# Conditioned Mamba block: layer norm, convolution, selective scan and gated output projection

A Trainium2 kernel in raw Bass, and a series of changes to it. Each change is traced through the code, then its result is given.

The kernel takes the batch two sequences at a time, and each group passes through steps c = 0 to 7, one per 128-channel chunk of the inner dimension. `over_groups` prints the first two and last two groups separately and runs the rest in a `Fori` loop, two groups per trip. PE does the transposes, projections and state sums in eight PSUM banks; the scalar engine does modulation, exponentials and logarithms; the vector engine does the statistics, convolution taps, clamps and scans; the pool engine does products and the residual; the sync engine moves data. Each step of group g also prepares part of group g + 1, with two-deep buffers indexed by the parity of the group or chunk. Counting semaphores alone order the engines: each producer adds to its count, and `need` makes a consumer wait for a threshold computed from g, c and e.

## The inputs

The reference program's inputs, by name, type and shape:

~~~text
x: float32 [64, 128, 512]
cond_2048: float32 [64, 1024]
L0_cond_ln_g: float32 [512]
L0_cond_ln_b: float32 [512]
L0_cond_ada_w: float32 [1536, 1024]
L0_cond_ada_b: float32 [1536]
L0_cond_in_proj_w: float32 [2048, 512]
L0_cond_conv_w: float32 [1024, 4]
L0_cond_conv_b: float32 [1024]
L0_cond_x_proj_w: float32 [96, 1024]
L0_cond_dt_proj_w: float32 [1024, 64]
L0_cond_dt_proj_b: float32 [1024]
L0_cond_A_log: float32 [1024, 16]
L0_cond_D_param: float32 [1024]
L0_cond_out_proj_w: float32 [512, 1024]
~~~

## The kernel

This version passes the check below.

~~~python
from contextlib import ExitStack
import concourse.bass as bass
from concourse import mybir
P = 128
def mamba_block(nc, x, c_t, ln_g, ln_b, ada_wt, ada_b_col, ada_b_gate, in_wt, conv_w, conv_b, xproj_wt, dt_wt,
                dt_b, a_log, d_param, out_wt, eye, out):
    F32 = mybir.dt.float32
    ACT = mybir.ActivationFunctionType
    ALU = mybir.AluOpType
    B, S, D = x.shape
    DI = in_wt.shape[1] // 2
    RB = xproj_wt.shape[2]
    R = dt_wt.shape[0]
    N = (RB - R) // 2
    TAPS = conv_w.shape[2]
    KC = c_t.shape[0]
    BG = 2
    G = B // BG
    T = BG * S
    KD = D // P
    NC = DI // P
    HN = N // 2
    U = HN * T
    NH = 4
    EPS = 1e-5
    SILU_LOW = -40.0
    SOFTPLUS_HIGH = 30.0
    FRONT = {0: (0, 1), 1: (2, 3), 2: (4, 5), 3: (6, 7)}
    bc_dram = nc.dram_tensor("bc_rows", (2, 2 * N, T), F32, kind="Internal").ap()
    gate_dram = nc.dram_tensor("gate_rows", (B, D), F32, kind="Internal").ap()
    x_g = x.rearrange("(g b) t d -> g t b d", b=BG)
    out_g = out.rearrange("(g b) t d -> g t b d", b=BG)
    ctx = ExitStack()
    with ctx:
        def sb(name, shape):
            return ctx.enter_context(nc.sbuf_tensor(name, shape, F32))
        def sem(name):
            return ctx.enter_context(nc.semaphore(name))
        w_in = sb("w_in", [P, KD, 2 * DI])
        w_out = sb("w_out", [P, NC, D])
        w_x = sb("w_x", [P, NC, RB])
        w_dt = sb("w_dt", [P, DI])
        a_neg = sb("a_neg", [P, NC, N])
        cw = sb("cw", [P, NC, TAPS])
        cb = sb("cb", [P, NC])
        dtb = sb("dtb", [P, NC])
        dpar = sb("dpar", [P, NC])
        lng = sb("lng", [P, KD])
        lnb = sb("lnb", [P, KD])
        adb = sb("adb", [P, 2 * KD])
        ident = sb("ident", [P, P])
        eps_t = sb("eps_t", [P, 1])
        mod_a = sb("mod_a", [P, KD, B])
        mod_b = sb("mod_b", [P, KD, B])
        x_ln = sb("x_ln", [P, BG, D])
        st6 = sb("st6", [P, BG, 6])
        mv = sb("mv", [P, BG, 2])
        rstd = sb("rstd", [P, BG])
        xn = sb("xn", [P, 2, KD, T])
        acc = sb("acc", [P, 2, T])
        sig_u = sb("sig_u", [P, 2, T])
        u = sb("u", [P, 2, NC, T])
        xdbl = sb("xdbl", [P, 2, T])
        b_bc = sb("b_bc", [P, N, T])
        c_bc = sb("c_bc", [P, N, T])
        sp = sb("sp", [P, T])
        dt = sb("dt", [P, 2, T])
        xdt = sb("xdt", [P, 2, T])
        z_c = sb("z_c", [P, 2, T])
        sig_z = sb("sig_z", [P, 2, T])
        dec = sb("dec", [P, 2, HN, BG, S])
        h = sb("h", [P, NH, U])
        x_res = sb("x_res", [P, BG, D])
        gate = sb("gate", [P, BG, D])
        og = sb("og", [P, BG, D])
        pb = [ctx.enter_context(nc.psum_tensor(f"pb{i}", [P, 512], F32)) for i in range(8)]
        ps_in = pb[0:2]
        ps_dt = pb[2][:, 0:T]
        ps_z = pb[3][:, 0:T]
        ps_y = pb[4:6]
        ps_o = pb[6:8]
        ps_x = pb[7]
        b_flat = b_bc[:, :, :].rearrange("p n t -> p (n t)")
        c_flat = c_bc[:, :, :].rearrange("p n t -> p (n t)")
        h_flat = h[:, :, :].rearrange("p a n -> p (a n)")
        dec_flat = dec[:, :, :, :, :].rearrange("p a n b t -> p (a n b t)")
        ada_w = [flat[:, j * 3 * D:(j + 1) * 3 * D]
                 for flat in (b_flat, h_flat, dec_flat) for j in range(flat.shape[1] // (3 * D))][0:KC]
        used = [0]
        def lend(rows, n):
            used[0] += n
            return c_flat[0:rows, used[0] - n:used[0]]
        cond, cond_s = lend(P, KC * B), lend(P, KC * B)
        gate_bias, gate_rows = lend(B, D), lend(B, D)
        mod_t = lend(P, KD * B).rearrange("p (k b) -> p k b", k=KD)
        s_cond = sem("cond_loaded")
        s_small = sem("small_loaded")
        s_ada = sem("ada_loaded")
        s_wts = sem("weights_loaded")
        s_gb = sem("gate_bias_loaded")
        s_zeroed = sem("zeroed")
        s_eps = sem("eps_ready")
        s_cmin = sem("cond_clamped")
        s_csig = sem("cond_sigmoid_part")
        s_csilu = sem("cond_silu")
        s_ada_mm = sem("ada_products")
        s_gate_row = sem("gate_row_ready")
        s_gate_st = sem("gate_rows_stored")
        s_adb1 = sem("scale_bias_plus_one")
        s_modt = sem("mod_b_part")
        s_mod = sem("mod_ready")
        s_aexp = sem("a_exp")
        s_aneg = sem("a_neg_ready")
        s_xl = sem("x_loaded")
        s_st = sem("stats_taken")
        s_var = sem("var_ready")
        s_lnv = sem("ln_var")
        s_rstd = sem("rstd_ready")
        s_xhat = sem("xhat_ready")
        s_tr = sem("xhat_transposed")
        s_xn = sem("xn_ready")
        s_xin = sem("in_proj_x")
        s_acc = sem("conv_started")
        s_tap = sem("conv_tap")
        s_conv = sem("conv_ready")
        s_sgu = sem("sigmoid_u_part")
        s_sigu = sem("sigmoid_u")
        s_u = sem("u_ready")
        s_xp = sem("x_proj")
        s_xd = sem("xdbl_ready")
        s_bcst = sem("bc_rows_stored")
        s_bl = [sem(f"b_loaded{k}") for k in range(2)]
        s_cl = [sem(f"c_loaded{k}") for k in range(2)]
        s_dtp = sem("dt_proj")
        s_q = sem("softplus_clamped")
        s_e = sem("softplus_exp")
        s_l = sem("softplus_log")
        s_dt = sem("dt_ready")
        s_xdt = sem("xdt_ready")
        s_dec = sem("decay_ready")
        s_dbu = sem("input_term_ready")
        s_scan = sem("states_ready")
        s_hc = sem("weighted_states_ready")
        s_y = sem("y_unit_summed")
        s_z = sem("in_proj_z")
        s_zc = sem("z_clamped")
        s_sgz = sem("sigmoid_z_part")
        s_sigz = sem("sigmoid_z")
        s_w = sem("silu_z")
        s_yd = sem("y_with_skip")
        s_yz = sem("gated_y_ready")
        s_gl = sem("gate_loaded")
        s_xrl = sem("x_res_loaded")
        s_oc = sem("out_proj_chunk")
        s_og = sem("gated_out")
        s_res = sem("result_ready")
        s_out = sem("result_stored")
        def need(eng, s, v):
            if not (isinstance(v, int) and v <= 0):
                eng.wait_ge(s, v)
        def more(g):
            return min(g, G) if isinstance(g, int) else g
        def exists(g):
            return not (isinstance(g, int) and g >= G)
        def later(g, c, k):
            return g + (c + k) // NC, (c + k) // NC, (c + k) % NC
        def over_groups(eng, step):
            for g in (0, 1):
                for c in range(NC):
                    step(g, g % 2, c)
            with eng.Fori(1, G // 2 - 1) as i:
                for half in (0, 1):
                    for c in range(NC):
                        step(2 * i + half, half, c)
            for g in (G - 2, G - 1):
                for c in range(NC):
                    step(g, g % 2, c)
        block = ctx.enter_context(nc.Block())
        @block.sync
        def _(eng):
            def load_x(g):
                eng.dma_start(x_ln[:, :, :], x_g[g]).then_inc(s_xl, 16)
            def store_bc(g, par):
                need(eng, s_xd, g + 1)
                eng.dma_start(bc_dram[par], xdbl[R:RB, par, :]).then_inc(s_bcst, 16)
                eng.wait_ge(s_bcst, 16 * (g + 1))
            def spread(dst, par, row, done):
                rows = bc_dram[par, row:row + HN, :].rearrange("n t -> (n t)")[None, :]
                eng.dma_start(dst.rearrange("p n t -> p (n t)"), rows.to_broadcast([P, U])).then_inc(done, 16)
            def load_b(par, k):
                spread(b_bc[:, k * HN:(k + 1) * HN, :], par, k * HN, s_bl[k])
            def load_c(par, k):
                spread(c_bc[:, k * HN:(k + 1) * HN, :], par, N + k * HN, s_cl[k])
            def load_out_operands(g):
                eng.dma_start(x_res[:, :, :], x_g[g]).then_inc(s_xrl, 16)
                rows = gate_g[g][None, :]
                eng.dma_start(gate[:, :, :].rearrange("p b d -> p (b d)"),
                              rows.to_broadcast([P, BG * D])).then_inc(s_gl, 16)
            def store_out(g):
                need(eng, s_res, BG * (g + 1))
                eng.dma_start(out_g[g], x_res[:, :, :]).then_inc(s_out, 16)
                need(eng, s_out, 16 * (g + 1))
            gate_g = gate_dram.rearrange("(g b) d -> g (b d)", b=BG)
            eng.dma_start(cond, c_t.rearrange("k p b -> p k b")).then_inc(s_cond, 16)
            load_x(0)
            small = [(ident[:, :], eye), (a_neg[:, :, :], a_log), (cw[:, :, :], conv_w), (cb[:, :], conv_b),
                     (dtb[:, :], dt_b), (dpar[:, :], d_param), (lng[:, :], ln_g), (lnb[:, :], ln_b),
                     (adb[:, :], ada_b_col), (w_x[:, :, :], xproj_wt.rearrange("k p r -> p k r")),
                     (w_dt[0:R, :], dt_wt)]
            assert len(small) == SMALL
            for dst, src in small:
                eng.dma_start(dst, src).then_inc(s_small, 16)
            eng.dma_start(gate_bias, ada_b_gate.to_broadcast([B, D])).then_inc(s_gb, 16)
            for k in range(KC):
                eng.dma_start(ada_w[k], ada_wt[k]).then_inc(s_ada, 16)
            eng.dma_start(w_in[:, :, :], in_wt.rearrange("(k p) e -> p k e", p=P)).then_inc(s_wts, 16)
            eng.dma_start(w_out[:, :, :], out_wt.rearrange("(k p) e -> p k e", p=P)).then_inc(s_wts, 16)
            eng.wait_ge(s_gate_row, 1)
            eng.dma_start(gate_dram, gate_rows).then_inc(s_gate_st, 16)
            eng.wait_ge(s_gate_st, 16)
            eng.wait_ge(s_mod, 2)
            eng.wait_ge(s_tr, KD)
            load_x(1)
            store_bc(0, 0)
            for k in range(2):
                load_b(0, k)
                load_c(0, k)
            load_out_operands(0)
            def step(g, par, c):
                if c == 0 and exists(g + 2):
                    need(eng, s_tr, KD * (g + 2))
                    load_x(g + 2)
                if c == 3 and not (isinstance(g, int) and g == 0):
                    store_out(g - 1)
                    need(eng, s_og, BG * g)
                    load_out_operands(g)
                if c == 6 and exists(g + 1):
                    store_bc(g + 1, 1 - par)
                if c == 7 and exists(g + 1):
                    for k in range(2):
                        need(eng, s_dbu, 2 * (NC * g + c) + k + 1)
                        load_b(1 - par, k)
                        need(eng, s_hc, 2 * (NC * g + c) + k + 1)
                        load_c(1 - par, k)
            over_groups(eng, step)
            store_out(G - 1)
        @block.tensor
        def _(pe):
            def transposes(g):
                need(pe, s_xhat, BG * (g + 1))
                need(pe, s_conv, NC * g)
                for k in range(KD):
                    for b in range(BG):
                        last = nc.tensor.transpose(ps_in[k // 2][:, (k % 2) * T + b * S:(k % 2) * T + (b + 1) * S],
                                                   x_ln[:, b, k * P:(k + 1) * P], ident[:, :])
                    last.then_inc(s_tr, 1)
            def in_proj_x(g, par, e):
                if e == 0:
                    need(pe, s_xn, BG * KD * (g + 1))
                if e >= 2:
                    need(pe, s_conv, NC * g + e - 1)
                for k in range(KD):
                    last = nc.tensor.matmul(ps_in[e % 2][:, 0:T], w_in[:, k, e * P:(e + 1) * P], xn[:, par, k, :],
                                            start=(k == 0), stop=(k == KD - 1))
                last.then_inc(s_xin, 1)
            def x_proj(g, par, e):
                need(pe, s_u, NC * g + e + 1)
                if e == 0:
                    need(pe, s_og, BG * (g - 1))
                last = nc.tensor.matmul(ps_x[0:RB, 0:T], w_x[:, e, :], u[:, par, e, :],
                                        start=(e == 0), stop=(e == NC - 1))
                if e == NC - 1:
                    last.then_inc(s_xp, 1)
            def dt_proj(g, par, c):
                if c == 0:
                    need(pe, s_xd, g + 1)
                need(pe, s_dt, NC * g + c)
                nc.tensor.matmul(ps_dt, w_dt[:, c * P:(c + 1) * P], xdbl[:, par, :],
                                 start=True, stop=True).then_inc(s_dtp, 1)
            def in_proj_z(g, par, c):
                need(pe, s_zc, NC * g + c)
                for k in range(KD):
                    last = nc.tensor.matmul(ps_z, w_in[:, k, DI + c * P:DI + (c + 1) * P], xn[:, par, k, :],
                                            start=(k == 0), stop=(k == KD - 1))
                last.then_inc(s_z, 1)
            def sum_states(g, c, k):
                need(pe, s_hc, 2 * (NC * g + c) + k + 1)
                if k == 0:
                    need(pe, s_yd, NC * g + c - 1)
                for n in range(HN):
                    last = nc.tensor.matmul(ps_y[c % 2][:, 0:T], ident[:, :],
                                            h[:, (2 * c + k) % NH, n * T:(n + 1) * T],
                                            start=(k == 0 and n == 0), stop=(k == 1 and n == HN - 1))
                last.then_inc(s_y, 1)
            def out_proj(g, par):
                need(pe, s_yz, NC * (g + 1))
                need(pe, s_og, BG * g)
                need(pe, s_xd, more(g + 2))
                for c in range(NC):
                    for b in range(BG):
                        last = nc.tensor.matmul(ps_o[b][:, 0:D], u[:, par, c, b * S:(b + 1) * S], w_out[:, c, :],
                                                start=(c == 0), stop=(c == NC - 1))
                    last.then_inc(s_oc, 1)
            pe.wait_ge(s_csilu, 1)
            pe.wait_ge(s_ada, 16 * KC)
            for m in range(2 * KD):
                for k in range(KC):
                    last = nc.tensor.matmul(ps_in[0][:, m * B:(m + 1) * B], ada_w[k][:, m * P:(m + 1) * P],
                                            cond_s[:, k * B:(k + 1) * B], start=(k == 0), stop=(k == KC - 1))
            last.then_inc(s_ada_mm, 1)
            for k in range(KC):
                last = nc.tensor.matmul(ps_o[0][0:B, 0:D], cond_s[:, k * B:(k + 1) * B],
                                        ada_w[k][:, 2 * D:3 * D], start=(k == 0), stop=(k == KC - 1))
            last.then_inc(s_ada_mm, 1)
            pe.wait_ge(s_small, 16 * SMALL)
            pe.wait_ge(s_mod, 2)
            transposes(0)
            pe.wait_ge(s_wts, 32)
            for e in range(NC):
                in_proj_x(0, 0, e)
                if e:
                    x_proj(0, 0, e - 1)
            x_proj(0, 0, NC - 1)
            pe.wait_ge(s_zeroed, 1)
            dt_proj(0, 0, 0)
            in_proj_z(0, 0, 0)
            transposes(1)
            dt_proj(0, 0, 1)
            pe.wait_ge(s_gate_row, 1)
            def step(g, par, c):
                if exists(g + 1):
                    for e in FRONT.get(c - 2, ()):
                        x_proj(g + 1, 1 - par, e)
                    for e in FRONT.get(c, ()):
                        in_proj_x(g + 1, 1 - par, e)
                g2, flip, c2 = later(g, c, 2)
                if exists(g2):
                    dt_proj(g2, par ^ flip, c2)
                sum_states(g, c, 0)
                g1, flip, c1 = later(g, c, 1)
                if exists(g1):
                    in_proj_z(g1, par ^ flip, c1)
                if c == 7 and exists(g + 2):
                    transposes(g + 2)
                sum_states(g, c, 1)
                if c == 0 and not (isinstance(g, int) and g == 0):
                    out_proj(g - 1, 1 - par)
            over_groups(pe, step)
            out_proj(G - 1, 1)
        @block.scalar
        def _(act):
            def sigmoid(src, dst, part, done, count):
                nc.scalar.activation(dst, src, ACT.Exp, scale=-1.0).then_inc(part, 1)
                need(act, part, 2 * count + 1)
                nc.scalar.activation(dst, dst, ACT.Ln, bias=1.0).then_inc(part, 1)
                need(act, part, 2 * count + 2)
                nc.scalar.activation(dst, dst, ACT.Exp, scale=-1.0).then_inc(done, 1)
            def rstd_of(g):
                need(act, s_var, g + 1)
                nc.scalar.activation(rstd[:, :], mv[:, :, 1], ACT.Ln, bias=eps_t[:, 0:1]).then_inc(s_lnv, 1)
                need(act, s_lnv, g + 1)
                nc.scalar.activation(rstd[:, :], rstd[:, :], ACT.Exp, scale=-0.5).then_inc(s_rstd, 1)
            def modulate(g, par):
                need(act, s_z, NC * (g - 1))
                for k in range(KD):
                    need(act, s_tr, KD * g + k // 2 * 2 + 2)
                    for b in range(BG):
                        nc.scalar.activation(
                            xn[:, par, k, b * S:(b + 1) * S],
                            ps_in[k // 2][:, (k % 2) * T + b * S:(k % 2) * T + (b + 1) * S], ACT.Identity,
                            scale=mod_col(mod_a, k, g, b), bias=mod_col(mod_b, k, g, b)).then_inc(s_xn, 1)
            def mod_col(mod, k, g, b):
                return mod[:, k, bass.ds(g * BG + b, 1)]
            def start_conv(g, e):
                need(act, s_xin, NC * g + e + 1)
                need(act, s_u, NC * g + e - 1)
                nc.scalar.activation(acc[:, e % 2, :], ps_in[e % 2][:, 0:T], ACT.Identity,
                                     scale=cw[:, e, TAPS - 1:TAPS], bias=cb[:, e:e + 1]).then_inc(s_acc, 1)
            def sigmoid_u(g, e):
                need(act, s_conv, NC * g + e + 1)
                sigmoid(acc[:, e % 2, :], sig_u[:, e % 2, :], s_sgu, s_sigu, NC * g + e)
            def xdbl_out(g, par):
                need(act, s_xp, g + 1)
                need(act, s_bcst, 16 * (g - 1))
                need(act, s_dtp, NC * (g - 1))
                nc.scalar.activation(xdbl[0:RB, par, :], ps_x[0:RB, 0:T], ACT.Copy).then_inc(s_xd, 1)
            def softplus(g, c):
                s = NC * g + c
                need(act, s_q, s + 1)
                nc.scalar.activation(sp[:, :], sp[:, :], ACT.Exp).then_inc(s_e, 1)
                need(act, s_e, s + 1)
                nc.scalar.activation(sp[:, :], sp[:, :], ACT.Ln, bias=1.0).then_inc(s_l, 1)
            def decays(g, c, k):
                s = NC * g + c
                need(act, s_dt, s + 1)
                need(act, s_scan, 2 * s + k - 1)
                for n in range(HN):
                    last = nc.scalar.activation(
                        dec[:, k, n, :, 1:S], dt[:, c % 2, :].rearrange("p (b t) -> p b t", b=BG)[:, :, 1:S],
                        ACT.Exp, scale=a_neg[:, c, k * HN + n:k * HN + n + 1])
                last.then_inc(s_dec, 1)
            def sigmoid_of_z(g, c):
                s = NC * g + c
                need(act, s_zc, s + 1)
                need(act, s_yz, s - 1)
                sigmoid(z_c[:, c % 2, :], sig_z[:, c % 2, :], s_sgz, s_sigz, s)
            nc.scalar.preload_act_table_set("natural_log_exp_and_others")
            act.wait_ge(s_cmin, 1)
            sigmoid(cond, cond_s, s_csig, s_csig, 0)
            act.wait_ge(s_small, 16 * SMALL)
            nc.scalar.activation(a_neg[:, :, :], a_neg[:, :, :], ACT.Exp).then_inc(s_aexp, 1)
            act.wait_ge(s_aexp, 1)
            nc.scalar.activation(a_neg[:, :, :], a_neg[:, :, :], ACT.Copy, scale=-1.0).then_inc(s_aneg, 1)
            act.wait_ge(s_eps, 1)
            rstd_of(0)
            act.wait_ge(s_mod, 2)
            modulate(0, 0)
            for e in range(NC):
                start_conv(0, e)
                if e:
                    sigmoid_u(0, e - 1)
            sigmoid_u(0, NC - 1)
            xdbl_out(0, 0)
            rstd_of(1)
            softplus(0, 0)
            act.wait_ge(s_aneg, 1)
            act.wait_ge(s_zeroed, 1)
            decays(0, 0, 0)
            decays(0, 0, 1)
            def step(g, par, c):
                g1, flip, c1 = later(g, c, 1)
                if exists(g1):
                    softplus(g1, c1)
                conv = FRONT.get(c - 1, ()) if exists(g + 1) else ()
                for e in conv:
                    start_conv(g + 1, e)
                if exists(g1):
                    decays(g1, c1, 0)
                if c == 0 and exists(g + 1):
                    modulate(g + 1, 1 - par)
                for e in conv:
                    sigmoid_u(g + 1, e)
                if exists(g1):
                    decays(g1, c1, 1)
                sigmoid_of_z(g, c)
                if c == 6 and exists(g + 2):
                    rstd_of(g + 2)
                if c == 5 and exists(g + 1):
                    xdbl_out(g + 1, 1 - par)
            over_groups(act, step)
        @block.vector
        def _(dve):
            v = nc.vector
            def statistics(g):
                need(dve, s_xl, 16 * (g + 1))
                for b in range(BG):
                    last = v.bn_stats(st6[:, b, :], x_ln[:, b, :])
                last.then_inc(s_st, 1)
            def aggregate():
                for b in range(BG):
                    last = v.bn_aggr(mv[:, b, :], st6[:, b, :])
                last.then_inc(s_var, 1)
            def normalize(g):
                need(dve, s_var, g + 1)
                need(dve, s_rstd, g + 1)
                for b in range(BG):
                    v.tensor_scalar(x_ln[:, b, :], x_ln[:, b, :], mv[:, b, 0:1], rstd[:, b:b + 1],
                                    ALU.subtract, ALU.mult).then_inc(s_xhat, 1)
            def convolve(g, e):
                count = NC * g + e
                need(dve, s_acc, count + 1)
                src = ps_in[e % 2][:, 0:T].rearrange("p (b t) -> p b t", b=BG)
                dst = acc[:, e % 2, :].rearrange("p (b t) -> p b t", b=BG)
                for j in range(1, TAPS):
                    v.scalar_tensor_tensor(out=dst[:, :, j:S], in0=src[:, :, 0:S - j],
                                           scalar=cw[:, e, TAPS - 1 - j:TAPS - j], in1=dst[:, :, j:S],
                                           op0=ALU.mult, op1=ALU.add).then_inc(s_tap, 1)
                    need(dve, s_tap, (TAPS - 1) * count + j)
                v.tensor_scalar(acc[:, e % 2, :], acc[:, e % 2, :], SILU_LOW, None, ALU.max).then_inc(s_conv, 1)
            def clamp_dt(g, c):
                need(dve, s_dtp, NC * g + c + 1)
                need(dve, s_dt, NC * g + c)
                v.tensor_scalar(sp[:, :], ps_dt, dtb[:, c:c + 1], SOFTPLUS_HIGH,
                                ALU.add, ALU.min).then_inc(s_q, 1)
            def make_dt(g, c, par):
                s = NC * g + c
                need(dve, s_l, s + 1)
                need(dve, s_dec, 2 * s - 2)
                v.scalar_tensor_tensor(out=dt[:, c % 2, :], in0=ps_dt, scalar=dtb[:, c:c + 1], in1=sp[:, :],
                                       op0=ALU.add, op1=ALU.max).then_inc(s_dt, 1)
                need(dve, s_dt, s + 1)
                need(dve, s_u, s + 1)
                v.tensor_tensor(xdt[:, c % 2, :], dt[:, c % 2, :], u[:, par, c, :], ALU.mult).then_inc(s_xdt, 1)
            def scan_unit(g, c, k):
                s = NC * g + c
                unit = 2 * s + k
                hb = h[:, (2 * c + k) % NH, :]
                need(dve, s_xdt, s + 1)
                if c == 0:
                    need(dve, s_bl[k], 16 * (g + 1))
                need(dve, s_y, unit - NH + 1)
                v.tensor_tensor(hb.rearrange("p (n t) -> p n t", n=HN),
                                xdt[:, c % 2, :][:, None, :].to_broadcast([P, HN, T]),
                                b_bc[:, k * HN:(k + 1) * HN, :], ALU.mult).then_inc(s_dbu, 1)
                need(dve, s_dbu, unit + 1)
                need(dve, s_dec, unit + 1)
                v.tensor_tensor_scan(hb, dec[:, k, :, :, :].rearrange("p n b t -> p (n b t)"), hb, 0.0,
                                     ALU.mult, ALU.add).then_inc(s_scan, 1)
            def clamp_z(g, c):
                s = NC * g + c
                need(dve, s_z, s + 1)
                need(dve, s_w, s - 1)
                v.tensor_scalar(z_c[:, c % 2, :], ps_z, SILU_LOW, None, ALU.max).then_inc(s_zc, 1)
            def skip(g, c, par):
                s = NC * g + c
                need(dve, s_y, 2 * s + 2)
                v.scalar_tensor_tensor(out=u[:, par, c, :], in0=u[:, par, c, :], scalar=dpar[:, c:c + 1],
                                       in1=ps_y[c % 2][:, 0:T], op0=ALU.mult, op1=ALU.add).then_inc(s_yd, 1)
            def apply_gate(g):
                need(dve, s_gl, 16 * (g + 1))
                need(dve, s_oc, NC * (g + 1))
                for b in range(BG):
                    need(dve, s_res, BG * (g - 1) + b + 1)
                    v.tensor_tensor(og[:, b, :], gate[:, b, :], ps_o[b][:, 0:D], ALU.mult).then_inc(s_og, 1)
            v.memset(eps_t[:, :], EPS).then_inc(s_eps, 1)
            dve.wait_ge(s_cond, 16)
            v.tensor_scalar(cond, cond, SILU_LOW, None, ALU.max).then_inc(s_cmin, 1)
            v.memset(w_dt[R:P, :], 0.0)
            v.memset(xdbl[RB:P, :, :], 0.0)
            statistics(0)
            dve.wait_ge(s_st, 1)
            aggregate()
            dve.wait_ge(s_csig, 3)
            dve.wait_ge(s_cmin, 1)
            v.tensor_tensor(cond_s, cond_s, cond, ALU.mult).then_inc(s_csilu, 1)
            dve.wait_ge(s_small, 16 * SMALL)
            v.tensor_scalar(adb[:, KD:2 * KD], adb[:, KD:2 * KD], 1.0, None, ALU.add).then_inc(s_adb1, 1)
            normalize(0)
            dve.wait_ge(s_ada_mm, 1)
            dve.wait_ge(s_adb1, 1)
            for k in range(KD):
                scale = ps_in[0][:, (KD + k) * B:(KD + k + 1) * B]
                v.tensor_scalar(mod_t[:, k, :], scale, adb[:, KD + k:KD + k + 1], lnb[:, k:k + 1],
                                ALU.add, ALU.mult).then_inc(s_modt, 1)
                last = v.tensor_scalar(mod_a[:, k, :], scale, adb[:, KD + k:KD + k + 1], lng[:, k:k + 1],
                                       ALU.add, ALU.mult)
            last.then_inc(s_mod, 1)
            dve.wait_ge(s_modt, KD)
            for k in range(KD):
                last = v.scalar_tensor_tensor(out=mod_b[:, k, :], in0=ps_in[0][:, k * B:(k + 1) * B],
                                              scalar=adb[:, k:k + 1], in1=mod_t[:, k, :], op0=ALU.add, op1=ALU.add)
            last.then_inc(s_mod, 1)
            dve.wait_ge(s_ada_mm, 2)
            dve.wait_ge(s_gb, 16)
            v.tensor_tensor(gate_rows, gate_bias, ps_o[0][0:B, 0:D], ALU.add).then_inc(s_gate_row, 1)
            v.memset(dec_flat, 0.0).then_inc(s_zeroed, 1)
            for e in range(NC):
                convolve(0, e)
            statistics(1)
            dve.wait_ge(s_st, 2)
            aggregate()
            clamp_dt(0, 0)
            make_dt(0, 0, 0)
            normalize(1)
            def step(g, par, c):
                g1, flip, c1 = later(g, c, 1)
                if exists(g1):
                    clamp_dt(g1, c1)
                scan_unit(g, c, 0)
                if exists(g1):
                    make_dt(g1, c1, par ^ flip)
                if exists(g + 1):
                    for e in FRONT.get(c - 1, ()):
                        convolve(g + 1, e)
                if exists(g + 2) and c == 6:
                    statistics(g + 2)
                if exists(g + 2) and c == 7:
                    normalize(g + 2)
                if c == 2 and not (isinstance(g, int) and g == 0):
                    apply_gate(g - 1)
                scan_unit(g, c, 1)
                if c == 6 and exists(g + 2):
                    need(dve, s_st, g + 3)
                clamp_z(g, c)
                if c == 6 and exists(g + 2):
                    aggregate()
                if c:
                    skip(g, c - 1, par)
                elif not (isinstance(g, int) and g == 0):
                    skip(g - 1, NC - 1, 1 - par)
            over_groups(dve, step)
            skip(G - 1, NC - 1, 1)
            apply_gate(G - 1)
        @block.gpsimd
        def _(pool):
            def weight_states(g, c, k):
                unit = 2 * (NC * g + c) + k
                hb = h[:, (2 * c + k) % NH, :]
                if c == 0:
                    need(pool, s_cl[k], 16 * (g + 1))
                need(pool, s_scan, unit + 1)
                nc.gpsimd.tensor_tensor(hb, hb, c_bc[:, k * HN:(k + 1) * HN, :].rearrange("p n t -> p (n t)"),
                                        ALU.mult).then_inc(s_hc, 1)
            def make_u(g, par, e):
                need(pool, s_sigu, NC * g + e + 1)
                need(pool, s_oc, NC * (g - 2) + e + 1)
                nc.gpsimd.tensor_tensor(u[:, par, e, :], acc[:, e % 2, :], sig_u[:, e % 2, :],
                                        ALU.mult).then_inc(s_u, 1)
            def silu_z(g, c):
                need(pool, s_sigz, NC * g + c + 1)
                nc.gpsimd.tensor_tensor(sig_z[:, c % 2, :], sig_z[:, c % 2, :], z_c[:, c % 2, :],
                                        ALU.mult).then_inc(s_w, 1)
            def gate_y(g, par, c):
                s = NC * g + c
                need(pool, s_w, s + 1)
                need(pool, s_yd, s + 1)
                nc.gpsimd.tensor_tensor(u[:, par, c, :], u[:, par, c, :], sig_z[:, c % 2, :],
                                        ALU.mult).then_inc(s_yz, 1)
            def add_residual(g):
                need(pool, s_xrl, 16 * (g + 1))
                for b in range(BG):
                    need(pool, s_og, BG * g + b + 1)
                    nc.gpsimd.tensor_tensor(x_res[:, b, :], x_res[:, b, :], og[:, b, :],
                                            ALU.add).then_inc(s_res, 1)
            for e in range(NC):
                make_u(0, 0, e)
            def step(g, par, c):
                weight_states(g, c, 0)
                first = isinstance(g, int) and g == 0 and c == 0
                gp, flip, cp = later(g, c, -1)
                if not first:
                    silu_z(gp, cp)
                weight_states(g, c, 1)
                if exists(g + 1):
                    for e in FRONT.get(c - 1, ()):
                        make_u(g + 1, 1 - par, e)
                if not first:
                    gate_y(gp, par ^ (flip & 1), cp)
                if c == 3 and not (isinstance(g, int) and g == 0):
                    add_residual(g - 1)
            over_groups(pool, step)
            silu_z(G - 1, NC - 1)
            gate_y(G - 1, 1, NC - 1)
            add_residual(G - 1)
SMALL = 11
def columns(vector, parts):
    return vector.reshape(parts, P).T
def kernel(x, cond_2048, L0_cond_ln_g, L0_cond_ln_b, L0_cond_ada_w, L0_cond_ada_b, L0_cond_in_proj_w, L0_cond_conv_w,
           L0_cond_conv_b, L0_cond_x_proj_w, L0_cond_dt_proj_w, L0_cond_dt_proj_b, L0_cond_A_log, L0_cond_D_param,
           L0_cond_out_proj_w):
    import numpy as np
    import concourse.bacc as bacc
    from concourse.bass_utils import run_bass_kernel_spmd
    (x, cond, ln_g, ln_b, ada_w, ada_b, in_w, conv_w, conv_b, x_w, dt_w, dt_b, a_log, d_param, out_w) = [
        np.asarray(a) for a in
        (x, cond_2048, L0_cond_ln_g, L0_cond_ln_b, L0_cond_ada_w, L0_cond_ada_b, L0_cond_in_proj_w, L0_cond_conv_w,
         L0_cond_conv_b, L0_cond_x_proj_w, L0_cond_dt_proj_w, L0_cond_dt_proj_b, L0_cond_A_log, L0_cond_D_param,
         L0_cond_out_proj_w)]
    D, DI = x.shape[2], in_w.shape[0] // 2
    kd, nch, kc = D // P, DI // P, cond.shape[1] // P
    arrays = {
        "x": x,
        "c_t": cond.T.reshape(kc, P, cond.shape[0]),
        "ln_g": columns(ln_g, kd),
        "ln_b": columns(ln_b, kd),
        "ada_wt": ada_w.T.reshape(kc, P, 3 * D),
        "ada_b_col": columns(ada_b[0:2 * D], 2 * kd),
        "ada_b_gate": ada_b[2 * D:].reshape(1, D),
        "in_wt": in_w.T,
        "conv_w": conv_w.reshape(nch, P, -1).transpose(1, 0, 2),
        "conv_b": columns(conv_b, nch),
        "xproj_wt": x_w.T.reshape(nch, P, -1),
        "dt_wt": dt_w.T,
        "dt_b": columns(dt_b, nch),
        "a_log": a_log.reshape(nch, P, -1).transpose(1, 0, 2),
        "d_param": columns(d_param, nch),
        "out_wt": out_w.T,
        "eye": np.eye(P, dtype=np.float32),
    }
    arrays = {name: np.ascontiguousarray(a) for name, a in arrays.items()}
    nc = bacc.Bacc("TRN2", target_bir_lowering=False, num_devices=1)
    args = [nc.dram_tensor(name, a.shape, mybir.dt.from_np(a.dtype), kind="ExternalInput").ap()
            for name, a in arrays.items()]
    out = nc.dram_tensor("out", x.shape, mybir.dt.float32, kind="ExternalOutput").ap()
    mamba_block(nc, *args, out)
    got = run_bass_kernel_spmd(nc, [arrays], core_ids=[0])
    return got.results[0]["out"]
~~~

## The check

Each version is built for the chip and then run in the instruction-level simulator with its race detector on. The run must end, and the outputs must be finite and agree with the reference within bounds. A version can fail by a data race (a PSUM bank conflict among them), a semaphore race, a deadlock, NaN or inf, wrong values, a read of memory that it has not written, or a refusal by the build. The simulator fills memory that was never written with NaN and refuses most reads of bytes that still belong to an earlier tile.

## Change 1, to the kernel above

~~~diff
--- before.py
+++ after.py
@@ -75,11 +75,10 @@
         og = sb("og", [P, BG, D])
         pb = [ctx.enter_context(nc.psum_tensor(f"pb{i}", [P, 512], F32)) for i in range(8)]
         ps_in = pb[0:2]
-        ps_dt = pb[2][:, 0:T]
-        ps_z = pb[3][:, 0:T]
+        ps_x = pb[2]
+        ps_z, ps_dt = pb[3][:, 0:T], pb[3][:, T:2 * T]
         ps_y = pb[4:6]
         ps_o = pb[6:8]
-        ps_x = pb[7]
         b_flat = b_bc[:, :, :].rearrange("p n t -> p (n t)")
         c_flat = c_bc[:, :, :].rearrange("p n t -> p (n t)")
         h_flat = h[:, :, :].rearrange("p a n -> p (a n)")
@@ -154,12 +153,10 @@
         s_oc = sem("out_proj_chunk")
         s_og = sem("gated_out")
         s_res = sem("result_ready")
-        s_out = sem("result_stored")
+        s_st_out = [sem(f"result_stored{b}") for b in range(BG)]
         def need(eng, s, v):
             if not (isinstance(v, int) and v <= 0):
                 eng.wait_ge(s, v)
-        def more(g):
-            return min(g, G) if isinstance(g, int) else g
         def exists(g):
             return not (isinstance(g, int) and g >= G)
         def later(g, c, k):
@@ -197,9 +194,11 @@
                 eng.dma_start(gate[:, :, :].rearrange("p b d -> p (b d)"),
                               rows.to_broadcast([P, BG * D])).then_inc(s_gl, 16)
             def store_out(g):
-                need(eng, s_res, BG * (g + 1))
-                eng.dma_start(out_g[g], x_res[:, :, :]).then_inc(s_out, 16)
-                need(eng, s_out, 16 * (g + 1))
+                for b in range(BG):
+                    need(eng, s_res, BG * g + b + 1)
+                    eng.dma_start(out_g[g][:, b, :], x_res[:, b, :]).then_inc(s_st_out[b], 16)
+                for b in range(BG):
+                    eng.wait_ge(s_st_out[b], 16 * (g + 1))
             gate_g = gate_dram.rearrange("(g b) d -> g (b d)", b=BG)
             eng.dma_start(cond, c_t.rearrange("k p b -> p k b")).then_inc(s_cond, 16)
             load_x(0)
@@ -266,7 +265,7 @@
             def x_proj(g, par, e):
                 need(pe, s_u, NC * g + e + 1)
                 if e == 0:
-                    need(pe, s_og, BG * (g - 1))
+                    need(pe, s_xd, g)
                 last = nc.tensor.matmul(ps_x[0:RB, 0:T], w_x[:, e, :], u[:, par, e, :],
                                         start=(e == 0), stop=(e == NC - 1))
                 if e == NC - 1:
@@ -295,7 +294,6 @@
             def out_proj(g, par):
                 need(pe, s_yz, NC * (g + 1))
                 need(pe, s_og, BG * g)
-                need(pe, s_xd, more(g + 2))
                 for c in range(NC):
                     for b in range(BG):
                         last = nc.tensor.matmul(ps_o[b][:, 0:D], u[:, par, c, b * S:(b + 1) * S], w_out[:, c, :],
@@ -363,7 +361,7 @@
             def modulate(g, par):
                 need(act, s_z, NC * (g - 1))
                 for k in range(KD):
-                    need(act, s_tr, KD * g + k // 2 * 2 + 2)
+                    need(act, s_tr, KD * g + k + 1)
                     for b in range(BG):
                         nc.scalar.activation(
                             xn[:, par, k, b * S:(b + 1) * S],
@@ -438,13 +436,13 @@
                     decays(g1, c1, 0)
                 if c == 0 and exists(g + 1):
                     modulate(g + 1, 1 - par)
+                if c == 6 and exists(g + 2):
+                    rstd_of(g + 2)
                 for e in conv:
                     sigmoid_u(g + 1, e)
                 if exists(g1):
                     decays(g1, c1, 1)
                 sigmoid_of_z(g, c)
-                if c == 6 and exists(g + 2):
-                    rstd_of(g + 2)
                 if c == 5 and exists(g + 1):
                     xdbl_out(g + 1, 1 - par)
             over_groups(act, step)
@@ -456,7 +454,7 @@
                 for b in range(BG):
                     last = v.bn_stats(st6[:, b, :], x_ln[:, b, :])
                 last.then_inc(s_st, 1)
-            def aggregate():
+                need(dve, s_st, g + 1)
                 for b in range(BG):
                     last = v.bn_aggr(mv[:, b, :], st6[:, b, :])
                 last.then_inc(s_var, 1)
@@ -528,8 +526,6 @@
             v.memset(w_dt[R:P, :], 0.0)
             v.memset(xdbl[RB:P, :, :], 0.0)
             statistics(0)
-            dve.wait_ge(s_st, 1)
-            aggregate()
             dve.wait_ge(s_csig, 3)
             dve.wait_ge(s_cmin, 1)
             v.tensor_tensor(cond_s, cond_s, cond, ALU.mult).then_inc(s_csilu, 1)
@@ -557,8 +553,6 @@
             for e in range(NC):
                 convolve(0, e)
             statistics(1)
-            dve.wait_ge(s_st, 2)
-            aggregate()
             clamp_dt(0, 0)
             make_dt(0, 0, 0)
             normalize(1)
@@ -572,22 +566,19 @@
                 if exists(g + 1):
                     for e in FRONT.get(c - 1, ()):
                         convolve(g + 1, e)
-                if exists(g + 2) and c == 6:
-                    statistics(g + 2)
-                if exists(g + 2) and c == 7:
-                    normalize(g + 2)
-                if c == 2 and not (isinstance(g, int) and g == 0):
-                    apply_gate(g - 1)
+                if exists(g + 2):
+                    if c == 6:
+                        statistics(g + 2)
+                    if c == 7:
+                        normalize(g + 2)
                 scan_unit(g, c, 1)
-                if c == 6 and exists(g + 2):
-                    need(dve, s_st, g + 3)
                 clamp_z(g, c)
-                if c == 6 and exists(g + 2):
-                    aggregate()
                 if c:
                     skip(g, c - 1, par)
                 elif not (isinstance(g, int) and g == 0):
                     skip(g - 1, NC - 1, 1 - par)
+                if c == 2 and not (isinstance(g, int) and g == 0):
+                    apply_gate(g - 1)
             over_groups(dve, step)
             skip(G - 1, NC - 1, 1)
             apply_gate(G - 1)
~~~

The change gives ps_x bank pb[2], puts ps_z and ps_dt in the two halves of pb[3], stores results per b, and moves or replaces several waits and calls. Two things are to be checked: whether PE writes to either half of pb[3] are ordered against vector-engine reads of the other, and whether modulate, waiting for s_tr at KD * g + k + 1, is ordered against transposes still writing that ps_in bank.

`dt_proj(0, 0, 0)` writes columns T to 2T of `pb[3]` and raises `s_dtp`. Next on PE, `in_proj_z(0, 0, 0)` calls `need(pe, s_zc, NC * g + c)` with value 0, so it does not wait and writes columns 0 to T. `clamp_dt(0, 0)` waits only for `s_dtp` at 1 and reads the upper half. Those accesses to one bank are unordered, which is a fault. An earlier one stands in front of it: `dt_proj(0, 0, 0)` waits for `s_xd`, hence for `x_proj` and `in_proj_x`, and the latter waits for all 8 `s_xn` increments of `modulate(0, 0)`.

`transposes(0)` puts k = 0 and k = 1 into the two halves of `ps_in[0]`, and each k raises `s_tr` once. `modulate(0, 0)` at k = 0 now passes at `s_tr` = 1 and reads `pb[0]` while the k = 1 transposes may still be writing that bank. The Trainium skill's page "PSUM — Partial Sum Buffer" states that two engines on one bank and quadrant collide even at disjoint columns. The scalar read of `pb[0]` races with PE.

Verdict: it fails with a data race.

Result: the version failed with a data race.

~~~text
PsumBankConflict: PSUM bank conflict (core 0): Activation READ(pb0) and the earlier PE WRITE(pb0) both use PSUM bank 0, partitions 0-31, and nothing orders them: the earlier instruction is PE instruction #76 and engine Activation is only synchronized with PE instructions through #74. Two engines may not access one 2048-byte PSUM bank within the same 32-partition quadrant at the same time, reads included and whether or not their bytes overlap (here partitions 0-127 on PE and 0-127 on Activation): the bank is one single-ported RAM per partition and the hardware does not arbitrate. On trn2 the NEFF runs to completion and NRT reports TRAINIUM_NC_ERROR_TYPE_PSUM_COLLISION (NRT_EXEC_COMPLETED_WITH_ERR, code 1004), a colliding read can return corrupted data and a colliding Activation or DVE write is mostly dropped; measured for every pairing of a PE write, an Activation read or write and a DVE read or write in one block, clean across quadrants and across banks. Order the two with a semaphore wait, or put them on different banks. (neuron-cc's scheduler fences such pairs, in a pass concourse does not run; Tile serializes the accesses to each PSUM bank.)
[cut]
~~~

## Change 2, to the kernel above

~~~diff
--- before.py
+++ after.py
@@ -79,7 +79,7 @@
         ps_z = pb[3][:, 0:T]
         ps_y = pb[4:6]
         ps_o = pb[6:8]
-        ps_x = pb[7]
+        ps_x = pb[0]
         b_flat = b_bc[:, :, :].rearrange("p n t -> p (n t)")
         c_flat = c_bc[:, :, :].rearrange("p n t -> p (n t)")
         h_flat = h[:, :, :].rearrange("p a n -> p (a n)")
@@ -158,8 +158,6 @@
         def need(eng, s, v):
             if not (isinstance(v, int) and v <= 0):
                 eng.wait_ge(s, v)
-        def more(g):
-            return min(g, G) if isinstance(g, int) else g
         def exists(g):
             return not (isinstance(g, int) and g >= G)
         def later(g, c, k):
@@ -263,14 +261,13 @@
                     last = nc.tensor.matmul(ps_in[e % 2][:, 0:T], w_in[:, k, e * P:(e + 1) * P], xn[:, par, k, :],
                                             start=(k == 0), stop=(k == KD - 1))
                 last.then_inc(s_xin, 1)
-            def x_proj(g, par, e):
-                need(pe, s_u, NC * g + e + 1)
-                if e == 0:
-                    need(pe, s_og, BG * (g - 1))
-                last = nc.tensor.matmul(ps_x[0:RB, 0:T], w_x[:, e, :], u[:, par, e, :],
-                                        start=(e == 0), stop=(e == NC - 1))
-                if e == NC - 1:
-                    last.then_inc(s_xp, 1)
+            def x_proj(g, par):
+                need(pe, s_conv, NC * (g + 1))
+                need(pe, s_u, NC * (g + 1))
+                for e in range(NC):
+                    last = nc.tensor.matmul(ps_x[0:RB, 0:T], w_x[:, e, :], u[:, par, e, :],
+                                            start=(e == 0), stop=(e == NC - 1))
+                last.then_inc(s_xp, 1)
             def dt_proj(g, par, c):
                 if c == 0:
                     need(pe, s_xd, g + 1)
@@ -292,15 +289,14 @@
                                             h[:, (2 * c + k) % NH, n * T:(n + 1) * T],
                                             start=(k == 0 and n == 0), stop=(k == 1 and n == HN - 1))
                 last.then_inc(s_y, 1)
-            def out_proj(g, par):
-                need(pe, s_yz, NC * (g + 1))
-                need(pe, s_og, BG * g)
-                need(pe, s_xd, more(g + 2))
-                for c in range(NC):
-                    for b in range(BG):
-                        last = nc.tensor.matmul(ps_o[b][:, 0:D], u[:, par, c, b * S:(b + 1) * S], w_out[:, c, :],
-                                                start=(c == 0), stop=(c == NC - 1))
-                    last.then_inc(s_oc, 1)
+            def out_proj(g, par, c):
+                need(pe, s_yz, NC * g + c + 1)
+                if c == 0:
+                    need(pe, s_og, BG * g)
+                for b in range(BG):
+                    last = nc.tensor.matmul(ps_o[b][:, 0:D], u[:, par, c, b * S:(b + 1) * S], w_out[:, c, :],
+                                            start=(c == 0), stop=(c == NC - 1))
+                last.then_inc(s_oc, 1)
             pe.wait_ge(s_csilu, 1)
             pe.wait_ge(s_ada, 16 * KC)
             for m in range(2 * KD):
@@ -318,9 +314,7 @@
             pe.wait_ge(s_wts, 32)
             for e in range(NC):
                 in_proj_x(0, 0, e)
-                if e:
-                    x_proj(0, 0, e - 1)
-            x_proj(0, 0, NC - 1)
+            x_proj(0, 0)
             pe.wait_ge(s_zeroed, 1)
             dt_proj(0, 0, 0)
             in_proj_z(0, 0, 0)
@@ -329,8 +323,8 @@
             pe.wait_ge(s_gate_row, 1)
             def step(g, par, c):
                 if exists(g + 1):
-                    for e in FRONT.get(c - 2, ()):
-                        x_proj(g + 1, 1 - par, e)
+                    if c == 5:
+                        x_proj(g + 1, 1 - par)
                     for e in FRONT.get(c, ()):
                         in_proj_x(g + 1, 1 - par, e)
                 g2, flip, c2 = later(g, c, 2)
@@ -342,11 +336,13 @@
                     in_proj_z(g1, par ^ flip, c1)
                 if c == 7 and exists(g + 2):
                     transposes(g + 2)
+                if not (isinstance(g, int) and g == 0 and c < 2):
+                    gm, flip, cm = later(g, c, -2)
+                    out_proj(gm, par ^ (flip & 1), cm)
                 sum_states(g, c, 1)
-                if c == 0 and not (isinstance(g, int) and g == 0):
-                    out_proj(g - 1, 1 - par)
             over_groups(pe, step)
-            out_proj(G - 1, 1)
+            for c in (NC - 2, NC - 1):
+                out_proj(G - 1, 1, c)
         @block.scalar
         def _(act):
             def sigmoid(src, dst, part, done, count):
~~~

The change moves ps_x to pb[0], runs each group's x_proj matmuls together, and spreads out_proj over the steps, one chunk per step and two chunks behind. Two things are to be checked: whether x_proj writes pb[0] only after convolve's last read and transposes reuses it only after xdbl_out, and whether each out_proj chunk's s_yz and s_og waits are met by work not queued behind that chunk.

`start_conv` and `convolve` read the even chunks of `in_proj_x` from `pb[0]`. In PE step c == 5, `x_proj(g + 1, ...)` waits for `s_conv` at NC * (g + 2); `convolve` raises it once per e, after its last tap and after `s_acc` from `start_conv`. All reads are over by then. The eight matmuls stand together, so no other start falls inside their group. In step 6, `dt_proj` for chunk 0 of group g + 1 waits for `s_xd` at g + 2, raised by `xdbl_out`; `transposes(g + 2)` follows in step 7, as `transposes(1)` follows `dt_proj(0, 0, 0)`.

Step c issues `out_proj` for the chunk two back. Its `s_yz` comes from `gate_y` in pool step c - 1, fed by `skip` in vector step c - 1, whose `s_y` comes from `sum_states` in PE step c - 2. Chunk 0, in step 2, waits for `s_og` at 2g from `apply_gate(g - 1)`; that waits for `s_oc` at 8g, completed by chunk 7 in PE step 1. Both sources are ahead in PE's queue. Besides `out_proj`, only the prologue's gate-row product starts a group in `ps_o`, and PE waits for `s_gate_row` before the first step.

Verdict: it passes the check.

Result: the version passed the check.

## Change 3, to the kernel above

~~~diff
--- before.py
+++ after.py
@@ -75,11 +75,10 @@
         og = sb("og", [P, BG, D])
         pb = [ctx.enter_context(nc.psum_tensor(f"pb{i}", [P, 512], F32)) for i in range(8)]
         ps_in = pb[0:2]
-        ps_dt = pb[2][:, 0:T]
-        ps_z = pb[3][:, 0:T]
+        ps_x = pb[2]
+        ps_z, ps_dt = pb[3][:, 0:T], pb[3][:, T:2 * T]
         ps_y = pb[4:6]
         ps_o = pb[6:8]
-        ps_x = pb[7]
         b_flat = b_bc[:, :, :].rearrange("p n t -> p (n t)")
         c_flat = c_bc[:, :, :].rearrange("p n t -> p (n t)")
         h_flat = h[:, :, :].rearrange("p a n -> p (a n)")
~~~

The change moves ps_x from pb[7] to pb[2] and places ps_z and ps_dt in the two halves of pb[3], with all waits unchanged. Two things are to be checked: whether in_proj_z and dt_proj write pb[3] only when clamp_dt, make_dt and clamp_z are not reading it, and whether x_proj restarts ps_x only after xdbl_out has read the previous group's sum.

In the PE prologue `dt_proj(0, 0, 0)` writes columns T to 2T of `pb[3]` and raises `s_dtp` to 1. `in_proj_z(0, 0, 0)` follows directly; its `need(pe, s_zc, NC * g + c)` has value 0 and issues no wait, so its matmuls write columns 0 to T of the same bank. On the vector engine `clamp_dt(0, 0)` waits for `s_dtp` at 1 and reads `ps_dt`. That count says `dt_proj` is complete and says nothing of `in_proj_z`, which raises `s_z`, a semaphore `clamp_dt` does not wait on. The Trainium skill's page "PSUM — Partial Sum Buffer" states that two engines may not access one bank and quadrant together, whatever the columns. The read of the upper half therefore races with the PE writes to the lower half.

`ps_x` is alone in `pb[2]`. `xdbl_out` for group g raises `s_xd` to g + 1, and `dt_proj` for chunk 0 of group g waits for that count on PE before any `x_proj` of group g + 1 is issued. That place holds; the collision on `pb[3]` decides.

Verdict: it fails with a data race.

Result: the version failed with a data race.

~~~text
PsumBankConflict: PSUM bank conflict (core 0): DVE READ(pb3) and the earlier PE WRITE(pb3) both use PSUM bank 3, partitions 0-31, and nothing orders them: the earlier instruction is PE instruction #125 and engine DVE is only synchronized with PE instructions through #121. Two engines may not access one 2048-byte PSUM bank within the same 32-partition quadrant at the same time, reads included and whether or not their bytes overlap (here partitions 0-127 on PE and 0-127 on DVE): the bank is one single-ported RAM per partition and the hardware does not arbitrate. On trn2 the NEFF runs to completion and NRT reports TRAINIUM_NC_ERROR_TYPE_PSUM_COLLISION (NRT_EXEC_COMPLETED_WITH_ERR, code 1004), a colliding read can return corrupted data and a colliding Activation or DVE write is mostly dropped; measured for every pairing of a PE write, an Activation read or write and a DVE read or write in one block, clean across quadrants and across banks. Order the two with a semaphore wait, or put them on different banks. (neuron-cc's scheduler fences such pairs, in a pass concourse does not run; Tile serializes the accesses to each PSUM bank.)
[cut]
~~~
